# A change to a kernel

A Trainium2 kernel in raw Bass. Each change is traced through the code before it is run; then its result is given, and at the end why.

## The inputs

From the reference program:

~~~python
kernel_name = 'mk_adaln_d1_jaxref_r8_c681f4'
~~~

The reference program's inputs, by name, type and shape:

~~~text
L0_attn_x: float32 [8, 512, 128]
L0_attn_w_qkv: float32 [384, 128]
L0_attn_w_out: float32 [128, 128]
L0_attn_b_out: float32 [128]
L0_ffn_k0: bool [256, 512]
L0_ffn_k1: bool [512, 512]
L0_ffn_k2: bool [512, 128]
L0_ffn_s0: float32 []
L0_ffn_s1: float32 []
L0_ffn_s2: float32 []
L0_c: float32 [8, 128]
L0_wmod: float32 [128, 768]
~~~

## The kernel

This version passes the check below. Parts that the changes do not touch are left out, as marked.

~~~python
from contextlib import ExitStack
import numpy as np
import concourse.bass as bass
from concourse import mybir
F32 = mybir.dt.float32
BF16 = mybir.dt.bfloat16
U8 = mybir.dt.uint8
ALU = mybir.AluOpType
ACT = mybir.ActivationFunctionType
AX_X = mybir.AxisListType.X
P = 128
B = 8
S = 512
D = 128
H = 16
HD = D // H
QUAD = 4
NQ = H // QUAD
TB = S // P
HALF = 2 * S
F = 512
KC = F // P
PARTS = 3
NROW = PARTS * PARTS * HD
MROW = 96
EPS = 1e-5
TWO_ONES = float(np.array([0x3F803F80], np.uint32).view(np.float32)[0])
E_DMAS = PARTS + 1
SCALE = HD ** -0.5
PAIR = True
PATHS = "DVDVDVDVDVDVDVDV"
P_RING = 8
F_RING = 2
LAG = 2
def before(kinds, n):
    return sum(PATHS[m] in kinds for m in range(n + 1))
N_A = before("A", H - 1)
N_V = before("V", H - 1)
N_P = N_A + N_V
assert N_P % 2 == 0
MISC = [
    (0, "hT", 1), (1, "q", 1), (2, "k", 1), (3, "h2T", -2), (4, "l0_0", -2), (5, "l0_1", -2), (6, "l0_2", -2),
    (7, "l0_3", -2), (8, "v", 1), (9, "l1_0", -2), (10, "l1_1", -2), (11, "l1_2", -2), (12, "x1", -1),
    (13, "l1_3", -2), (14, "y", -2),
]
LONG = ("l1_0", "l1_1", "l1_2", "l1_3", "y")
STEP = {name: step for step, name, _ in MISC}
MISC_LAST = {
    B - 1: [(0, "h2T", -2), (1, "l0_0", -2), (2, "l0_1", -2), (3, "l0_2", -2), (4, "l0_3", -2), (5, "l1_0", -2),
            (6, "l1_1", -2), (7, "l1_2", -2), (8, "l1_3", -2), (9, "y", -2), (10, "x1", -1), (13, "h2T", -1),
            (14, "l0_0", -1), (15, "l0_1", -1)],
    B: [(0, "l0_2", -2), (0, "l0_3", -2), (6, "l1_0", -2), (7, "l1_1", -2), (8, "x1", -1), (9, "l1_2", -2),
        (10, "h2T", -1), (11, "l1_3", -2), (12, "y", -2)],
    B + 1: [(0, "l0_0", -2), (1, "l0_1", -2), (2, "l0_2", -2), (3, "l0_3", -2), (4, "l1_0", -2), (5, "l1_1", -2),
            (6, "l1_2", -2), (7, "l1_3", -2), (8, "y", -2)],
}
EVENTS = {
    "den_ln": (7, 1), "den_exp": (8, 0), "att": (8, 1, "pool"), "st2": (13, 0), "mv2": (14, 0), "rs2_ln": (14, 1),
    "rs2_exp": (15, 0), "x1n": (15, 0, "pool"),
}
EVENTS_LAST = {
    B - 1: {"st2": (11, 0), "mv2": (11, 1), "rs2_ln": (12, 0), "rs2_exp": (12, 1), "x1n": (12, 1, "dve")},
    B: {"den_ln": (7, 0), "den_exp": (7, 1), "att": (8, 0, "dve"), "st2": (8, 1), "mv2": (9, 0), "rs2_ln": (9, 0),
        "rs2_exp": (9, 0), "x1n": (9, 0, "dve")},
}
def misc_of(b):
    return MISC_LAST.get(b, MISC) if isinstance(b, int) else MISC
def event(b, name):
    return EVENTS_LAST.get(b, {}).get(name, EVENTS[name]) if isinstance(b, int) else EVENTS[name]
def live(beta):
    return not isinstance(beta, int) or 0 <= beta < B
def adaln_block(nc, x, w_qkv, w_out, b_out, k0, k1, k2, s0, s1, s2, c, wmod, out):
    x_t = x.rearrange("b (t p) d -> p (b t) d", p=P)
    parts_q = nc.dram_tensor("parts_q", (NQ, PARTS, QUAD * HD, S), BF16, kind="Internal").ap()
    parts_k = nc.dram_tensor("parts_k", (NQ, PARTS, QUAD * HD, S), BF16, kind="Internal").ap()
    gate_rows = nc.dram_tensor("gate_rows", (B, 3 * D), F32, kind="Internal").ap()
    out_t = out.rearrange("b (t p) d -> p (b t) d", p=P)
    with ExitStack() as ctx:
        def sb(name, shape, dt=F32):
            return ctx.enter_context(nc.sbuf_tensor(name, shape, dt))
        def sem(name):
            return ctx.enter_context(nc.semaphore(name))
        Z = ctx.enter_context(nc.psum_tensor("Z", [P, 2, HALF], F32))
        SA = ctx.enter_context(nc.psum_tensor("SA", [P, 2, S], F32))
        OP = ctx.enter_context(nc.psum_tensor("OP", [P, S], F32))
        MB = ctx.enter_context(nc.psum_tensor("MB", [P, S], F32))
        MB4 = MB[:, :].rearrange("p (t d) -> p t d", t=TB)
        QH = sb("QH", [P, H, S], BF16)
        KH = sb("KH", [P, H, S], BF16)
        prob = sb("prob", [P, P_RING, TB * S])
        cub = sb("cub", [P, F_RING, 2, HALF])
        sq = sb("sq", [P, 2, HALF])
        zc = sb("zc", [P, 2, S])
        Vq = sb("Vq", [P, TB, H, HD, 2])
        Vn = sb("Vn", [P, TB, H, HD])
        SQ = sb("SQ", [P, PARTS, S], BF16)
        SK = sb("SK", [P, PARTS, S], BF16)
# ... lines 98 to 102 left out
        OT = sb("OT", [P, 2, S])
# ... lines 104 to 112 left out
        gB = sb("gB", [P, D])
        x1 = sb("x1", [P, TB, D])
        x1k = sb("x1k", [P, TB, D])
        x1n = sb("x1n", [P, TB, D])
        h2T = sb("h2T", [P, S])
        hid = [sb("hid0", [P, KC, S]), sb("hid1", [P, KC, S])]
        y = sb("y", [P, TB, D])
# ... lines 120 to 131 left out
        rs1 = sb("rs1", [P, TB])
        st2 = sb("st2", [P, TB, 6])
        mv2 = sb("mv2", [P, TB, 2])
        rs2 = sb("rs2", [P, TB])
        epst = sb("epst", [P, 1])
# ... lines 137 to 192 left out
        s_a = sem("s_a")
        s_mx = sem("s_mx")
        s_mt = sem("s_mt")
        s_ms = sem("s_ms")
        s_mp = sem("s_mp")
        s_mrow = [sem(f"s_mrow{g}") for g in range(NQ)]
# ... lines 199 to 214 left out
        s_xn = sem("s_xn")
        s_st2 = sem("s_st2")
        s_mv2 = sem("s_mv2")
        s_ln2 = sem("s_ln2")
        s_rs2 = sem("s_rs2")
        s_x1n = sem("s_x1n")
        s_x1k = sem("s_x1k")
        s_dln = sem("s_dln")
        s_dinv = sem("s_dinv")
        s_att = sem("s_att")
        s_out = sem("s_out")
        def need(eng, s, n):
            if not isinstance(n, int) or n > 0:
                eng.wait_ge(s, n)
        def apart(eng, b):
            if not isinstance(b, int):
                eng.sem_inc(s_apart)
        def z_taken(eng, b, n, h):
            need(eng, s_cv, 2 * H * b + 2 * n + h + 1)
            if h == 0 and PATHS[n] == "A":
                need(eng, s_za, b * N_A + before("A", n))
            if h == 0 and PATHS[n] == "V":
                need(eng, s_zv, b * N_V + before("V", n))
        def cubic_ready(eng, b, n, h):
            need(eng, s_cv, 2 * H * b + 2 * n + h + 1)
            if h == 0 and PATHS[n] != "D":
                need(eng, s_cp, b * N_P + before("AV", n))
        def of_vector(n, h):
            return slice(S if h == 0 and PATHS[n] != "D" else 0, HALF)
        def quad_before(b, n):
            return (b, n // QUAD + 1) if n // QUAD < NQ - 1 else (b + 1, 0)
        tail = [(b, i) for b in (B, B + 1) for i in range(len(misc_of(b)))]
        BANKS = 5
        def bank_of(b, i):
            if not isinstance(b, int) or b < B:
                return MB[:, :], None
            k = tail.index((b, i))
            j = k % BANKS
            return (Z[:, (j - 1) // 2, (j - 1) % 2 * S:((j - 1) % 2 + 1) * S] if j else MB[:, :]), k
        def products_at(b, n):
            return [(name, b + off, bank_of(b, i)[0]) for i, (step, name, off) in enumerate(misc_of(b))
                    if step == n and live(b + off)]
        def batches(body):
            def run(eng):
                for b in range(-1, 3):
                    body(b)
                with eng.Fori(3, B - 2) as b:
                    body(b)
                for b in range(B - 2, B + 2):
                    body(b)
            return run
        def col(i, b):
            return mod[:, i, bass.ds(b, 1)]
        block = ctx.enter_context(nc.Block())
        def pe_setup(pe):
            pe.wait_ge(s_id, 2)
            pe.wait_ge(s_silu, 3)
            nc.tensor.transpose(MB[:, 0:B], c_sil, ident[0:B, 0:B]).then_inc(s_csT, 1)
            pe.wait_ge(ld_w, 3 * 16)
            for i in range(4):
                mm = nc.tensor.transpose(SA[:, 0, i * D:(i + 1) * D], w_rows[:, i, :], ident[:, :])
            mm.then_inc(s_wT, 1)
            pe.wait_ge(s_csil, 1)
            for n, i in enumerate((0, 1, 3, 4)):
                mm = nc.tensor.matmul(MB[:, 64 + n * B:64 + (n + 1) * B], wm[:, i * D:(i + 1) * D], csil,
                                 start=True, stop=True)
            mm.then_inc(s_modp, 1)
            for n, i in enumerate((2, 5)):
                mm = nc.tensor.matmul(SA[0:B, 1, n * D:(n + 1) * D], csil, wm[:, i * D:(i + 1) * D],
                                      start=True, stop=True)
            mm.then_inc(s_gatep, 1)
            pe.wait_ge(s_mod, 1)
            pe.wait_ge(s_wcp, 1)
        def misc_prev(b, i):
            while True:
                i, b = (i - 1, b) if i else (len(misc_of(b - 1)) - 1, b - 1)
                _, name, off = misc_of(b)[i]
                if live(b + off):
                    return name, b + off
                if isinstance(b, int) and b < -2:
                    return None
        def misc_product(pe, b, i, second=False):
            _, name, off = misc_of(b)[i]
            beta = b + off
            if not live(beta):
                return
            if not second:
                k = bank_of(b, i)[1]
                if k is None or k == 0:
                    prev = misc_prev(b, i)
                elif k < BANKS:
                    z_taken(pe, B - 1, H - 1, (k - 1) // 2)
                    prev = None
                else:
                    pb, pi = tail[k - BANKS]
                    prev = misc_of(pb)[pi][1], pb + misc_of(pb)[pi][2]
                if prev:
                    need(pe, s_taken[prev[0]], prev[1] + 1)
            bank = bank_of(b, i)[0]
            bank4 = bank.rearrange("p (t d) -> p t d", t=TB)
            if name == "hT":
                pe.wait_ge(s_xn, beta + 1)
                for t in range(TB):
                    mm = nc.tensor.transpose(bank4[:, t, :], xn[:, t, :], ident[:, :])
            elif name in "qk":
                pe.wait_ge(s_taken["hT"], beta + 1)
                mm = nc.tensor.matmul(bank, (wq if name == "q" else wk)[:, :], hT[:, :], start=True, stop=True)
            elif name == "v":
                for t in range(TB):
                    mm = nc.tensor.matmul(bank4[:, t, :], hT[:, t * P:(t + 1) * P], wv[:, :], start=True, stop=True)
            elif name == "x1":
                pe.wait_ge(s_att, beta + 1)
                pe.wait_ge(s_wog, beta + 1)
                for t in range(TB):
                    mm = nc.tensor.matmul(bank4[:, t, :], num[:, t * P:(t + 1) * P], woG[:, :], start=True, stop=True)
            elif name == "h2T":
                pe.wait_ge(s_x1n, beta + 1)
                for t in range(TB):
                    mm = nc.tensor.transpose(bank4[:, t, :], x1n[:, t, :], ident[:, :])
            elif name[:2] == "l0":
                pe.wait_ge(s_taken["h2T"], beta + 1)
                if isinstance(beta, int) and beta == 0:
                    pe.wait_ge(s_wts, 2)
                    pe.wait_ge(s_W0, 2)
                m = int(name[3])
                mm = nc.tensor.matmul(bank, W0[:, m * P:(m + 1) * P], h2T[:, :], start=True, stop=True)
            elif name[:2] == "l1":
                if not second:
                    for m in range(KC):
                        pe.wait_ge(s_taken[f"l0_{m}"], beta + 1)
                m = int(name[3])
                for kc in range(KC // 2, KC) if second else range(KC // 2):
                    mm = nc.tensor.matmul(bank, W1[:, kc, m * P:(m + 1) * P], hid[0][:, kc, :],
                                          start=(kc == 0), stop=(kc == KC - 1))
                if not second:
                    return
            elif name == "y":
                if not second:
                    pe.wait_ge(s_w2g, beta + 1)
                    for m in range(KC):
                        pe.wait_ge(s_taken[f"l1_{m}"], beta + 1)
                for t in range(TB // 2, TB) if second else range(TB // 2):
                    for kc in range(KC):
                        mm = nc.tensor.matmul(bank4[:, t, :], hid[1][:, kc, t * P:(t + 1) * P], W2G[:, kc, :],
                                              start=(kc == 0), stop=(kc == KC - 1))
                if not second:
                    return
            mm.then_inc(s_made[name], 1)
        def pe_batch(pe, b):
            def scores(b, n, h):
                if n == H:
                    b, n = b + 1, 0
                if not live(b):
                    return
                if n % QUAD == 0 and h == 0:
                    need(pe, s_mrow[n // QUAD], (b + 1) * PARTS * 16)
                if n:
                    z_taken(pe, b, n - 1, h)
                elif not isinstance(b, int) or b:
                    z_taken(pe, b - 1, H - 1, h)
                for t in range(2):
                    k0_ = (2 * h + t) * P
                    mm = nc.tensor.matmul(Z[:, h, t * S:(t + 1) * S], KH[:, n, k0_:k0_ + P], QH[:, n, :],
                                          start=True, stop=True)
                mm.then_inc(s_z, 1)
            def logits(n, qts):
                beta, g = (b, n // QUAD + 2) if n < 8 else (b + 1, n // QUAD - 2)
                if not live(beta):
                    return
                hh = QUAD * g + n % QUAD
                if n == 8 and qts[0] == 0 and isinstance(b, int) and b == -1:
                    pe.wait_ge(s_gate, 1)
                if n % QUAD == 0 and qts[0] == 0:
                    need(pe, s_qk[g], (beta + 1) * E_DMAS * 16)
                for qt in qts:
                    i = 64 * beta + TB * hh + qt
                    need(pe, s_mx, i - 1)
                    if n % QUAD == 0 and qt == TB - 1:
                        need(pe, s_ms, NQ * beta + g)
                    nc.tensor.matmul(SA[:, qt % 2, :], QH[0:MROW, hh, qt * P:(qt + 1) * P], KH[0:MROW, hh, :],
                                     start=True, stop=True).then_inc(s_a, 1)
            def maxima_across(n):
                beta, g = quad_before(b, n)
                if n % QUAD or not live(beta):
                    return
                follows = n != 8 or live(b + 1)
                pe.wait_ge(s_mx, TB * H * beta + TB * QUAD * (g + 1) + (2 if follows else 0))
                nc.tensor.transpose(SA[0:QUAD * TB, 1, 0:P], mx[:, g % 2, :], ident[:, :]).then_inc(s_mt, 1)
            def with_v(n):
                q = (n - LAG) // QUAD - 1
                tb = (n - LAG) % QUAD
                beta, g = (b, q) if q >= 0 else (b - 1, q + NQ)
                if not live(beta):
                    return
                if tb == 0:
                    need(pe, s_p, H * beta + QUAD * g + QUAD)
                    need(pe, s_vq, NQ * beta + g + 1)
                    need(pe, s_ot, NQ * beta + g)
                for j in range(QUAD):
                    hh = QUAD * g + j
                    mm = nc.tensor.matmul(OP[32 * j:32 * j + 2 * HD, :], Vq[:, tb, hh, :, :].rearrange("p d a -> p (d a)"),
                                          prob[:, hh % P_RING, tb * S:(tb + 1) * S],
                                          start=(tb == 0), stop=(tb == TB - 1), skip_group_check=True)
                mm.then_inc(s_pv, 1)
            for n in range(H):
                logits(n, (0, 1))
                with_v(n)
                scores(b, n + 1, 0)
                misc_at(pe, b, n, 0)
                logits(n, (2,))
                maxima_across(n)
# ... lines 426 to 428 left out
        def misc_at(pe, b, n, place):
            for i, m in enumerate(misc_of(b)):
                if m[0] == n and not place:
                    misc_product(pe, b, i)
                elif m[0] == n and m[1] in LONG:
                    misc_product(pe, b, i, second=True)
        @block.tensor
        def _(pe):
            pe_setup(pe)
            batches(lambda b: pe_batch(pe, b))(nc.tensor)
        def act_setup(act):
            nc.scalar.preload_act_table_set("natural_log_exp_and_others")
            act.wait_ge(ld_c, 16)
            nc.scalar.activation(c_exp, c_rows, ACT.Exp, scale=-1.0).then_inc(s_cexp, 1)
            act.wait_ge(s_eps, 1)
            act.wait_ge(s_mv1, 1)
            nc.scalar.activation(rs1[:, :], mv1[:, :, 1], ACT.Ln, bias=epst[:, 0:1]).then_inc(s_ln1, 1)
            act.wait_ge(s_ln1, 1)
            nc.scalar.activation(rs1[:, :], rs1[:, :], ACT.Exp, scale=-0.5).then_inc(s_rs1, 1)
            act.wait_ge(s_mod, 3)
        def act_batch(act, b):
            def from_z(n, h):
                if not live(b):
                    return
                i = 2 * H * b + 2 * n + h
                need(act, s_z, i + 1)
                if h == 0 and PATHS[n] == "A":
                    k = before("AV", n) - 1
                    need(act, s_cp, b * N_P + k - 1)
                    nc.scalar.activation(zc[:, k % 2, :], Z[:, h, 0:S], ACT.Copy).then_inc(s_za, 1)
                part = of_vector(n, h)
                need(act, s_cv, i - 1)
                nc.scalar.activation(sq[:, h, part], Z[:, h, part], ACT.Square).then_inc(s_sq, 1)
            def log_of(n):
                beta, m = (b, n - 1) if n else (b - 1, H - 1)
                if live(beta):
                    cubic_ready(act, beta, m, 0)
                    cubic_ready(act, beta, m, 1)
                    nc.scalar.activation(cub[:, m % F_RING], cub[:, m % F_RING], ACT.Ln, scale=-1.0,
                                         bias=2.0).then_inc(s_ln, 1)
            def exp_of(n):
                beta, m = (b, n - 1) if n else (b - 1, H - 1)
                if live(beta):
                    need(act, s_ln, H * beta + m + 1)
                    if isinstance(beta, int) and beta == 0 and m == 0:
                        act.wait_ge(s_wts, 2)
                        act.wait_ge(s_W0, 2)
                        act.wait_ge(s_gw, 16)
                    need(act, s_pv, QUAD * (NQ * beta + m // QUAD - 1))
                    nc.scalar.activation(prob[:, m % P_RING, :], cub[:, m % F_RING].rearrange("p a n -> p (a n)"),
                                         ACT.Exp, scale=-1.0).then_inc(s_p, 1)
            def misc(n, place):
                def at(step, where, beta):
                    return (n, place) == (step, where) and live(beta)
                for name, beta, bank in products_at(b, n) if place else ():
                    if name == "hT":
                        act.wait_ge(s_made["hT"], beta + 1)
                        need(act, s_made["v"], beta)
                        nc.scalar.activation(hT[:, :], bank, ACT.Identity, scale=col(1, beta), bias=col(0, beta))\
                            .then_inc(s_taken["hT"], 1)
                    if name in "qk":
                        act.wait_ge(s_made[name], beta + 1)
                        need(act, s_parts[name], beta * PARTS * 16)
                        nc.scalar.activation((SQ if name == "q" else SK)[:, 0, :], bank, ACT.Copy,
                                             scale=SCALE if name == "q" else 1.0).then_inc(s_part1, 1)
                    if name == "h2T":
                        act.wait_ge(s_made["h2T"], beta + 1)
                        need(act, s_made["l0_3"], beta)
                        nc.scalar.activation(h2T[:, :], bank, ACT.Identity, scale=col(3, beta), bias=col(2, beta))\
                            .then_inc(s_taken["h2T"], 1)
                if at(*event(b, "den_ln"), b - 1):
                    for g in range(2):
                        act.wait_ge(s_gat[g], b * (NQ // 2) * QUAD * 16)
                    nc.scalar.activation(den, den, ACT.Ln).then_inc(s_dln, 1)
                if at(*event(b, "den_exp"), b - 1):
                    act.wait_ge(s_dln, b)
                    nc.scalar.activation(den, den, ACT.Exp, scale=-1.0).then_inc(s_dinv, 1)
                if at(9, 0, b + 2):
                    act.wait_ge(s_mv1, b + 3)
                    need(act, s_xn, b + 2)
                    nc.scalar.activation(rs1[:, :], mv1[:, :, 1], ACT.Ln, bias=epst[:, 0:1]).then_inc(s_ln1, 1)
                if at(9, 1, b + 2):
                    act.wait_ge(s_ln1, b + 3)
                    nc.scalar.activation(rs1[:, :], rs1[:, :], ACT.Exp, scale=-0.5).then_inc(s_rs1, 1)
                if at(*event(b, "rs2_ln"), b - 1):
                    act.wait_ge(s_mv2, b)
                    need(act, s_x1n, b - 1)
                    nc.scalar.activation(rs2[:, :], mv2[:, :, 1], ACT.Ln, bias=epst[:, 0:1]).then_inc(s_ln2, 1)
                if at(*event(b, "rs2_exp"), b - 1):
                    act.wait_ge(s_ln2, b)
                    nc.scalar.activation(rs2[:, :], rs2[:, :], ACT.Exp, scale=-0.5).then_inc(s_rs2, 1)
# ... lines 520 to 527 left out
        def _(act):
            act_setup(act)
            batches(lambda b: act_batch(act, b))(nc.scalar)
        def dve_setup(dve):
# ... lines 532 to 551 left out
            dve.wait_ge(s_csT, 1)
            nc.vector.tensor_copy(csil, MB[:, 0:B]).then_inc(s_csil, 1)
            dve.wait_ge(s_wT, 1)
            for i, w in enumerate((wq, wk)):
                nc.vector.tensor_copy(w[:, :].rearrange("p (g d j) -> p g d j", g=NQ, d=HD),
                                      SA[:, 0, i * D:(i + 1) * D].rearrange("p (g j d) -> p g d j", g=NQ, d=HD))
            nc.vector.tensor_copy(wv[:, :], SA[:, 0, 2 * D:3 * D])
            nc.vector.tensor_copy(wo[:, :], SA[:, 0, 3 * D:4 * D]).then_inc(s_wcp, 1)
            dve.wait_ge(s_modp, 1)
            M4 = MB[:, 64:64 + 4 * B].rearrange("p (i b) -> p i b", i=4)
            nc.vector.tensor_copy(mod[:, :, :], M4).then_inc(s_mod, 1)
            dve.wait_ge(s_mod, 1)
            for i in (1, 3):
                nc.vector.tensor_scalar(mod[:, i, :], mod[:, i, :], 1.0, None, ALU.add).then_inc(s_mod, 1)
        def dve_gates(dve):
            dve.wait_ge(s_gatep, 1)
            nc.vector.tensor_copy(g_in, SA[0:B, 1, 0:2 * D]).then_inc(s_gate, 1)
            dve.wait_ge(s_gate, 1)
            nc.vector.tensor_scalar(g_sign, g_in, 0.0, 2.0, ALU.is_ge, ALU.mult)
            nc.vector.tensor_scalar(g_abs, g_in, -1.0, None, ALU.mult).then_inc(s_gate, 1)
            dve.wait_ge(s_gate, 2)
            nc.vector.tensor_tensor(g_abs, g_abs, g_in, ALU.max).then_inc(s_gate, 1)
            dve.wait_ge(s_gate, 3)
            nc.vector.tensor_scalar(g_abs, g_abs, 0.25, None, ALU.max)
            nc.vector.tensor_scalar(g_sign, g_sign, -1.0, None, ALU.add).then_inc(s_gate, 1)
            dve.wait_ge(s_gate, 4)
            nc.vector.tensor_tensor(g_sign, g_sign, g_abs, ALU.mult).then_inc(s_gate, 1)
            dve.wait_ge(s_gate, 5)
            dve.wait_ge(ld_s, 4 * 16)
            nc.vector.tensor_scalar(g_row[:, 0:D], g_sign[:, 0:D], 1.0, None, ALU.mult)
            nc.vector.tensor_tensor(g_row[:, D:2 * D], g_sign[:, 0:D], bo8, ALU.mult)
            nc.vector.tensor_scalar(g_row[:, 2 * D:3 * D], g_sign[:, D:2 * D], sv[0:B, 2:3], None, ALU.mult)\
                .then_inc(s_gate, 1)
            nc.vector.tensor_scalar(sv[:, 0:2], sv[:, 0:2], 2.0, None, ALU.mult).then_inc(s_sv, 1)
            nc.vector.memset(OP[:, :], 0.0)
            dve.wait_ge(s_sv, 1)
            dve.wait_ge(ld_k, 3 * 16)
            nc.vector.tensor_tensor(W0[:, :], k0u[:, 0, :], k0u[:, 1, :], ALU.subtract).then_inc(s_W0, 1)
            dve.wait_ge(s_W0, 1)
            nc.vector.tensor_scalar(W0[:, :], W0[:, :], 2.0, None, ALU.mult).then_inc(s_W0, 1)
        def dve_batch(dve, b):
            def from_z(n, h):
                if not live(b):
                    return
                if h == 0 and PATHS[n] == "V":
                    k = before("AV", n) - 1
                    need(dve, s_z, 2 * H * b + 2 * n + 1)
                    need(dve, s_cp, b * N_P + k - 1)
                    nc.vector.tensor_copy(zc[:, k % 2, :], Z[:, h, 0:S]).then_inc(s_zv, 1)
                need(dve, s_sq, 2 * H * b + 2 * n + h + 1)
                need(dve, s_p, H * b + n + 1 - F_RING)
                part = of_vector(n, h)
                nc.vector.scalar_tensor_tensor(cub[:, n % F_RING, h, part], sq[:, h, part], 3.0, Z[:, h, part],
                                               ALU.add, ALU.mult).then_inc(s_cv, 1)
            def maxima(n, qts):
                beta, g = (b, n // QUAD + 2) if n < 8 else (b + 1, n // QUAD - 2)
                if not live(beta):
                    return
                j = n % QUAD
                i = TB * H * beta + TB * (QUAD * g + j) + qts[0]
                need(dve, s_a, i + len(qts))
                if j == 0 and qts[0] == 0:
                    need(dve, s_mt, NQ * beta + g - 1)
                nc.vector.tensor_reduce(mx[:, g % 2, j * TB + qts[0]:j * TB + qts[-1] + 1],
                                        SA[:, qts[0] % 2:qts[-1] % 2 + 1, :], AX_X, ALU.max).then_inc(s_mx, len(qts))
            def take_maxima(n):
                beta, g = quad_before(b, n)
                if n % QUAD or not live(beta):
                    return
                i = NQ * beta + g
                dve.wait_ge(s_mt, i + 1)
                need(dve, s_mp, 4 * i)
                nc.vector.tensor_scalar(ms[:, :], SA[0:QUAD * TB, 1, 0:P], -1.0, -1.0, ALU.mult, ALU.add)\
                    .then_inc(s_ms, 1)
            def relu_of(name, beta, bank):
                layer, m = int(name[1]), int(name[3])
                dve.wait_ge(s_made[name], beta + 1)
                last = "l1_3" if layer == 0 else "y"
                if m == 0:
                    need(dve, s_made[last], beta)
                nc.vector.tensor_scalar(hid[layer][:, m, :], bank, sv[:, layer:layer + 1], 0.0, ALU.mult, ALU.max)\
                    .then_inc(s_taken[name], 1)
            def misc(n, place):
                def at(step, where, beta):
                    return (n, place) == (step, where) and live(beta)
                if n % QUAD == (LAG + QUAD - 1) % QUAD and place == 1:
                    q = (n - LAG) // QUAD - 1
                    beta, g = (b, q) if q >= 0 else (b - 1, q + NQ)
                    if live(beta):
                        i = NQ * beta + g
                        dve.wait_ge(s_pv, QUAD * (i + 1))
                        need(dve, s_gat[g % 2], (2 * beta + g // 2) * QUAD * 16)
                        nc.vector.tensor_copy(OT[:, g % 2, :], OP[:, :]).then_inc(s_ot, 1)
                if at(6, 0, b + 2):
                    dve.wait_ge(s_xa, 16 * (b + 3))
                    for t in range(TB):
                        bn = nc.vector.bn_stats(st1[:, t, :], xa[:, t, :])
                    bn.then_inc(s_st1, 1)
                if at(7, 1, b + 2):
                    dve.wait_ge(s_st1, b + 3)
                    need(dve, s_xn, b + 2)
                    apart(dve, b)
                    for t in range(TB):
                        bn = nc.vector.bn_aggr(mv1[:, t, :], st1[:, t, :])
                    bn.then_inc(s_mv1, 1)
                if at(*event(b, "st2"), b - 1):
                    dve.wait_ge(s_taken["x1"], b)
                    for t in range(TB):
                        bn = nc.vector.bn_stats(st2[:, t, :], x1[:, t, :])
                    bn.then_inc(s_st2, 1)
                if at(*event(b, "mv2"), b - 1):
                    dve.wait_ge(s_st2, b)
                    need(dve, s_x1n, b - 1)
                    apart(dve, b)
                    for t in range(TB):
                        bn = nc.vector.bn_aggr(mv2[:, t, :], st2[:, t, :])
                    bn.then_inc(s_mv2, 1)
                if at(*event(b, "att")[:2], b - 1) and event(b, "att")[2] == "dve":
                    dve.wait_ge(s_dinv, b)
                    nc.vector.tensor_tensor(num, num, den, ALU.mult).then_inc(s_att, 1)
                if at(*event(b, "x1n")[:2], b - 1) and event(b, "x1n")[2] == "dve":
                    dve.wait_ge(s_rs2, b)
                    need(dve, s_made["h2T"], b - 1)
                    for t in range(TB):
                        last = nc.vector.tensor_scalar(x1n[:, t, :], x1[:, t, :], mv2[:, t, 0:1], rs2[:, t:t + 1],
                                                       ALU.subtract, ALU.mult)
                    last.then_inc(s_x1n, 1)
            def take_products(n, long):
                for name, beta, bank in products_at(b, n):
                    if (name in LONG) != long:
                        continue
                    bank4 = bank.rearrange("p (t d) -> p t d", t=TB)
                    if name in "qk":
                        i = "qk".index(name)
                        dve.wait_ge(s_part1, 2 * beta + i + 1)
                        need(dve, s_part3, 2 * (beta - 1) + i + 1)
                        nc.vector.scalar_tensor_tensor(rem[:, i, :], bank, (SCALE, 1.0)[i], (SQ, SK)[i][:, 0, :],
                                                       ALU.mult, ALU.subtract).then_inc(s_taken[name], 1)
                    elif name[0] == "l":
                        relu_of(name, beta, bank)
                    elif name == "x1":
                        dve.wait_ge(s_made["x1"], beta + 1)
                        dve.wait_ge(s_xbg, beta + 1)
                        need(dve, s_x1k, beta)
                        need(dve, s_x1n, beta)
                        nc.vector.tensor_tensor(x1[:, :, :], bank4, xb[:, :, :], ALU.add).then_inc(s_taken["x1"], 1)
                    elif name == "v":
                        dve.wait_ge(s_made["v"], beta + 1)
                        need(dve, s_vq, NQ * beta)
                        nc.vector.tensor_copy(Vn[:, :, :, :].rearrange("p t h d -> p t (h d)"), bank4)\
                            .then_inc(s_taken["v"], 1)
                    elif name == "y":
                        dve.wait_ge(s_made["y"], beta + 1)
                        need(dve, s_x1k, beta + 1)
                        need(dve, s_out, 16 * beta)
                        nc.vector.tensor_tensor(y[:, :, :], bank4, x1k[:, :, :], ALU.add).then_inc(s_taken["y"], 1)
            for n in range(H):
                from_z(n, 0)
                if n:
                    take_products(n - 1, long=True)
                if PAIR and not (isinstance(b, int) and b == -1):
                    maxima(n, (0, 1))
                else:
                    maxima(n, (0,))
                    maxima(n, (1,))
                misc(n, 0)
                from_z(n, 1)
                take_maxima(n)
                if PAIR and n % QUAD and not (isinstance(b, int) and b == -1):
                    maxima(n, (2, 3))
                else:
                    maxima(n, (2,))
                    maxima(n, (3,))
                take_products(n, long=False)
                misc(n, 1)
                if n == 5 and isinstance(b, int) and b == -1:
                    dve_gates(dve)
        @block.vector
        def _(dve):
            dve_setup(dve)
            batches(lambda b: dve_batch(dve, b))(nc.vector)
        def pool_setup(pool):
            nc.gpsimd.memset(ident[:, :], 0.0).then_inc(s_id, 1)
            pool.wait_ge(s_id, 1)
            nc.gpsimd.affine_select(out=ident[:, :], in_=ident[:, :], compare_op=ALU.not_equal, fill=1.0, base=0,
                                    pattern=[[-1, P]], channel_multiplier=1).then_inc(s_id, 1)
            for t in (QH, KH):
                nc.gpsimd.memset(t[:, :, :].bitcast(F32), 0.0).then_inc(s_one, 1)
            pool.wait_ge(s_one, 2)
            nc.gpsimd.memset(KH[MROW:MROW + PARTS, :, :].bitcast(F32), TWO_ONES).then_inc(s_one, 1)
            pool.wait_ge(s_one, 3)
            nc.gpsimd.memset(Vq[:, :, :, :, :], 1.0).then_inc(s_one, 1)
            pool.wait_ge(ld_k, 3 * 16)
            nc.gpsimd.tensor_scalar(W1[:, :, :], k1u, 2.0, -1.0, ALU.mult, ALU.add).then_inc(s_wts, 1)
            nc.gpsimd.tensor_scalar(W2[:, :, :], k2u, 2.0, -1.0, ALU.mult, ALU.add).then_inc(s_wts, 1)
        def pool_batch(pool, b):
            def from_z(n):
                if not live(b) or PATHS[n] == "D":
                    return
                k = before("AV", n) - 1
                if PATHS[n] == "A":
                    need(pool, s_za, b * N_A + before("A", n))
                else:
                    need(pool, s_zv, b * N_V + before("V", n))
                need(pool, s_p, H * b + n + 1 - F_RING)
                zz, cc = zc[:, k % 2, :], cub[:, n % F_RING, 0, 0:S]
                nc.gpsimd.tensor_tensor(cc, zz, zz, ALU.mult).then_inc(s_q1, 1)
                need(pool, s_q1, 2 * (b * N_P + k) + 1)
                apart(pool, b)
                nc.gpsimd.tensor_scalar(cc, cc, 1.0, 3.0, ALU.mult, ALU.add).then_inc(s_q1, 1)
                need(pool, s_q1, 2 * (b * N_P + k) + 2)
                nc.gpsimd.tensor_tensor(cc, cc, zz, ALU.mult).then_inc(s_cp, 1)
            def normalise(beta, src, mv, rs, dst, s_rs, s_free, s_done, free):
                pool.wait_ge(s_rs, beta + 1)
                need(pool, s_free, free)
                apart(pool, beta)
                for t in range(TB):
                    last = nc.gpsimd.tensor_scalar(dst[:, t, :], src[:, t, :], mv[:, t, 0:1], rs[:, t:t + 1],
                                                   ALU.subtract, ALU.mult)
                last.then_inc(s_done, 1)
            def v_in(beta, g):
                if live(beta):
                    i = NQ * beta + g
                    pool.wait_ge(s_taken["v"], beta + 1)
                    need(pool, s_pv, QUAD * (i + 1 - NQ))
                    apart(pool, beta)
                    hs = slice(QUAD * g, QUAD * (g + 1))
                    nc.gpsimd.tensor_copy(Vq[:, :, hs, :, 0], Vn[:, :, hs, :]).then_inc(s_vq, 1)
            def misc(n, place):
                def at(step, where, beta):
                    return (n, place) == (step, where) and live(beta)
                for i, (name, dst) in enumerate((("q", SQ), ("k", SK))):
                    if at(STEP[name] + 1, 0, b + 1):
                        k = 2 * (b + 1) + i + 1
# ... lines 786 to 792 left out
                if n % QUAD == 1 and place == 0:
                    beta, gg = quad_before(b, n - 1)
                    if live(beta):
                        k = 4 * (NQ * beta + gg)
                        pool.wait_ge(s_ms, NQ * beta + gg + 1)
                        need(pool, s_mrow[(gg - 1) % NQ], (beta + (gg > 0)) * PARTS * 16)
                        apart(pool, b)
# ... lines 800 to 819 left out
                if at(6, 1, b - 1):
                    pool.wait_ge(s_gA, 16 * b)
                    need(pool, s_made["x1"], b - 1)
                    nc.gpsimd.tensor_tensor(woG[:, :], wo[:, :], gA[:, 0:D], ALU.mult).then_inc(s_wog, 1)
                if at(6, 1, b - 1):
# ... lines 825 to 830 left out
                if at(0, 0, b - 2) :
                    pool.wait_ge(s_taken["x1"], b - 1)
                    need(pool, s_taken["y"], b - 2)
                    apart(pool, b)
                    nc.gpsimd.tensor_scalar(x1k[:, :, :], x1[:, :, :], 1.0, 0.0, ALU.mult, ALU.add).then_inc(s_x1k, 1)
                if at(*event(b, "x1n")[:2], b - 1) and event(b, "x1n")[2] == "pool":
                    normalise(b - 1, x1, mv2, rs2, x1n, s_rs2, s_made["h2T"], s_x1n, b - 1)
                if (n, place) == (3, 1):
                    v_in(b, 2)
# ... lines 840 to 849 left out
        def _(pool):
            pool_setup(pool)
            batches(lambda b: pool_batch(pool, b))(nc.gpsimd)
        def sp_setup(sp):
            sp.dma_start(xa[:, :, :], x_t[:, 0:TB, :]).then_inc(s_xa, 16)
            sp.dma_start(c_rows, c).then_inc(ld_c, 16)
            sp.dma_start(w_rows[:, 0:3, :], w_qkv.rearrange("(k p) d -> p k d", p=P)).then_inc(ld_w, 16)
            sp.dma_start(wm, wmod).then_inc(ld_w, 16)
            sp.dma_start(w_rows[:, 3, :], w_out).then_inc(ld_w, 16)
            for i, s in enumerate((s0, s1, s2)):
                sp.dma_start(sv[:, i:i + 1], s.partition_broadcast(P)).then_inc(ld_s, 16)
            sp.dma_start(bo8, b_out.partition_broadcast(B)).then_inc(ld_s, 16)
            sp.dma_start(k0u, k0.rearrange("(a p) n -> p a n", p=P)).then_inc(ld_k, 16)
            sp.dma_start(k1u, k1.rearrange("(a p) n -> p a n", p=P)).then_inc(ld_k, 16)
            sp.dma_start(k2u, k2.rearrange("(a p) n -> p a n", p=P)).then_inc(ld_k, 16)
        def sp_need(sp, b, s, n):
            need(sp, s, n)
            apart(sp, b)
        def sp_batch(sp, b):
            for g in range(NQ):
                if g == 0 and live(b - 1):
                    if isinstance(b, int) and b == 1:
                        sp.wait_ge(s_gw, 16)
                    sp_need(sp, b, s_xbg, b - 1)
# ... lines 874 to 877 left out
                if g == 1 and live(b + 1):
                    sp_need(sp, b, s_qk[NQ - 1], (b + 1) * E_DMAS * 16)
                    for i, (src, dst) in enumerate(((SQ, parts_q), (SK, parts_k))):
                        for a in range(PARTS):
                            if a < 2:
                                sp_need(sp, b, s_part3 if a else s_part1, 2 * (b + 1) + i + 1)
                            sp.dma_start(dst[:, a], src[:, a, :]).then_inc(s_parts["qk"[i]], 16)
                beta, gg = (b, NQ - 1) if g == 0 else (b + 1, g - 1)
                if live(beta):
                    sp_need(sp, b, s_z, 2 * QUAD * (NQ * (beta - 1) + gg + 1))
                    if isinstance(beta, int) and beta == 0 and gg == 0:
                        sp.wait_ge(s_one, 3)
                    heads = slice(QUAD * gg, QUAD * gg + QUAD)
                    if g == 1:
                        sp_need(sp, b, s_parts["q"], (beta + 1) * PARTS * 16)
                    for a in range(PARTS):
                        r = a * PARTS * HD
                        rows = parts_q[gg, a].rearrange("(d j) s -> d (j s)", d=HD)
                        sp.dma_start(QH[r:r + PARTS * HD, heads, :], rows.partition_broadcast(PARTS)).then_inc(s_qk[gg], 16)
                    if g == 1:
                        sp_need(sp, b, s_parts["k"], (beta + 1) * PARTS * 16)
                    rows = parts_k[gg].rearrange("c (d j) s -> (c d) (j s)", d=HD)
                    sp.dma_start(KH[0:NROW, heads, :], rows.partition_broadcast(PARTS)).then_inc(s_qk[gg], 16)
                if g == 2 and isinstance(b, int) and b == -1:
                    sp.wait_ge(s_gate, 6)
                    sp.dma_start(gate_rows, g_row).then_inc(s_gw, 16)
# ... lines 904 to 906 left out
                if g == 0 and live(b - 1):
                    sp_need(sp, b, s_taken["x1"], b - 1)
                    sp.dma_start(xb[:, :, :], x_t[:, bass.ds((b - 1) * TB, TB), :]).then_inc(s_xb, 16)
                beta, gg = (b, g + 1) if g < NQ - 1 else (b + 1, 0)
                if live(beta):
                    sp_need(sp, b, s_mp, 4 * (NQ * beta + gg + 1))
                    for a in range(PARTS):
                        sp.dma_start(QH[MROW + a:MROW + a + 1, QUAD * gg:QUAD * gg + QUAD, :], mp[:, a, :])\
                            .then_inc(s_mrow[gg], 16)
                beta, gg = (b, g - 2) if g >= 2 else (b - 1, g + 2)
                if live(beta):
                    sp_need(sp, b, s_ot, NQ * beta + gg + 1)
                    if gg == 0:
                        sp_need(sp, b, s_made["x1"], beta)
                    for j in range(QUAD):
                        r = 32 * gg + HD * j
# ... lines 923 to 927 left out
        def _(sp):
            sp_setup(sp)
            batches(lambda b: sp_batch(sp, b))(nc.sync)
            sp.wait_ge(s_out, 16 * B)
_INS = ["L0_attn_x", "L0_attn_w_qkv", "L0_attn_w_out", "L0_attn_b_out", "L0_ffn_k0", "L0_ffn_k1", "L0_ffn_k2",
        "L0_ffn_s0", "L0_ffn_s1", "L0_ffn_s2", "L0_c", "L0_wmod"]
def kernel(**inputs):
    import numpy as np
    import concourse.bacc as bacc
    from concourse.bass_utils import run_bass_kernel_spmd
    nc = bacc.Bacc("TRN2", target_bir_lowering=False, num_devices=1)
    arrays, args = {}, []
    for name in _INS:
# ... lines 941 to 944 left out
        args.append(nc.dram_tensor(name, a.shape, mybir.dt.from_np(a.dtype), kind="ExternalInput").ap())
    out = nc.dram_tensor("out", (B, S, D), F32, kind="ExternalOutput").ap()
# ... lines 947 to 950 left out
~~~

## The check

Each version is built for the chip and then run in the instruction-level simulator with its race detector on. The run must end, and the outputs must be finite and agree with the reference within bounds. A version can fail by a data race, a semaphore race, a deadlock, NaN or inf, wrong values, a read of memory that it has not written, or a refusal by the build. The simulator fills memory that was never written with NaN and refuses most reads of bytes that still belong to an earlier tile.

## Change 1, to the kernel above

~~~diff
--- before.py
+++ after.py
@@ -27,8 +27,7 @@
 TWO_ONES = float(np.array([0x3F803F80], np.uint32).view(np.float32)[0])
 E_DMAS = PARTS + 1
 SCALE = HD ** -0.5
-PAIR = True
-PATHS = "DVDVDVDVDVDVDVDV"
+PATHS = "DVAVVAAVVAAVDAAV"
 P_RING = 8
 F_RING = 2
 LAG = 2
@@ -47,10 +46,9 @@
 STEP = {name: step for step, name, _ in MISC}
 MISC_LAST = {
     B - 1: [(0, "h2T", -2), (1, "l0_0", -2), (2, "l0_1", -2), (3, "l0_2", -2), (4, "l0_3", -2), (5, "l1_0", -2),
-            (6, "l1_1", -2), (7, "l1_2", -2), (8, "l1_3", -2), (9, "y", -2), (10, "x1", -1), (13, "h2T", -1),
-            (14, "l0_0", -1), (15, "l0_1", -1)],
-    B: [(0, "l0_2", -2), (0, "l0_3", -2), (6, "l1_0", -2), (7, "l1_1", -2), (8, "x1", -1), (9, "l1_2", -2),
-        (10, "h2T", -1), (11, "l1_3", -2), (12, "y", -2)],
+            (6, "l1_1", -2), (7, "l1_2", -2), (8, "l1_3", -2), (9, "x1", -1), (9, "y", -2), (12, "h2T", -1),
+            (13, "l0_0", -1), (13, "l0_1", -1), (14, "l0_2", -1), (14, "l0_3", -1), (15, "l1_0", -1)],
+    B: [(0, "l1_1", -2), (6, "l1_2", -2), (7, "l1_3", -2), (8, "x1", -1), (9, "y", -2), (10, "h2T", -1)],
     B + 1: [(0, "l0_0", -2), (1, "l0_1", -2), (2, "l0_2", -2), (3, "l0_3", -2), (4, "l1_0", -2), (5, "l1_1", -2),
             (6, "l1_2", -2), (7, "l1_3", -2), (8, "y", -2)],
 }
@@ -59,7 +57,7 @@
     "rs2_exp": (15, 0), "x1n": (15, 0, "pool"),
 }
 EVENTS_LAST = {
-    B - 1: {"st2": (11, 0), "mv2": (11, 1), "rs2_ln": (12, 0), "rs2_exp": (12, 1), "x1n": (12, 1, "dve")},
+    B - 1: {"st2": (10, 0), "mv2": (10, 1), "rs2_ln": (11, 0), "rs2_exp": (11, 0), "x1n": (11, 1, "dve")},
     B: {"den_ln": (7, 0), "den_exp": (7, 1), "att": (8, 0, "dve"), "st2": (8, 1), "mv2": (9, 0), "rs2_ln": (9, 0),
         "rs2_exp": (9, 0), "x1n": (9, 0, "dve")},
 }
@@ -243,17 +241,22 @@
             return slice(S if h == 0 and PATHS[n] != "D" else 0, HALF)
         def quad_before(b, n):
             return (b, n // QUAD + 1) if n // QUAD < NQ - 1 else (b + 1, 0)
-        tail = [(b, i) for b in (B, B + 1) for i in range(len(misc_of(b)))]
-        BANKS = 5
+        tail = [(b, i) for b in (B - 1, B, B + 1) for i, (step, _, _) in enumerate(misc_of(b))
+                if b > B - 1 or step > 8]
+        BANKS = 3
         def bank_of(b, i):
-            if not isinstance(b, int) or b < B:
+            if not isinstance(b, int) or (b, i) not in tail:
                 return MB[:, :], None
             k = tail.index((b, i))
-            j = k % BANKS
-            return (Z[:, (j - 1) // 2, (j - 1) % 2 * S:((j - 1) % 2 + 1) * S] if j else MB[:, :]), k
+            return (SA[:, k % BANKS - 1, :] if k % BANKS else MB[:, :]), k
         def products_at(b, n):
             return [(name, b + off, bank_of(b, i)[0]) for i, (step, name, off) in enumerate(misc_of(b))
                     if step == n and live(b + off)]
+        def logits_bank(b, beta, h, qt):
+            pair = (TB * h + qt) // 2
+            if isinstance(b, int) and b == -1 and pair % 3:
+                return Z[:, pair % 3 - 1, :].rearrange("p (t s) -> p t s", t=2)
+            return SA
         def batches(body):
             def run(eng):
                 for b in range(-1, 3):
@@ -303,7 +306,7 @@
                 if k is None or k == 0:
                     prev = misc_prev(b, i)
                 elif k < BANKS:
-                    z_taken(pe, B - 1, H - 1, (k - 1) // 2)
+                    pe.wait_ge(s_ms, NQ * B)
                     prev = None
                 else:
                     pb, pi = tail[k - BANKS]
@@ -368,6 +371,8 @@
                     return
                 if n % QUAD == 0 and h == 0:
                     need(pe, s_mrow[n // QUAD], (b + 1) * PARTS * 16)
+                if isinstance(b, int) and b == 0 and n == 0:
+                    pe.wait_ge(s_mx, 2 * QUAD * TB - 4 + 2 * h)
                 if n:
                     z_taken(pe, b, n - 1, h)
                 elif not isinstance(b, int) or b:
@@ -388,10 +393,13 @@
                     need(pe, s_qk[g], (beta + 1) * E_DMAS * 16)
                 for qt in qts:
                     i = 64 * beta + TB * hh + qt
-                    need(pe, s_mx, i - 1)
+                    if isinstance(b, int) and b == -1:
+                        need(pe, s_mx, i // 2 * 2 - 4)
+                    else:
+                        need(pe, s_mx, i - 1)
                     if n % QUAD == 0 and qt == TB - 1:
                         need(pe, s_ms, NQ * beta + g)
-                    nc.tensor.matmul(SA[:, qt % 2, :], QH[0:MROW, hh, qt * P:(qt + 1) * P], KH[0:MROW, hh, :],
+                    nc.tensor.matmul(logits_bank(b, beta, hh, qt)[:, qt % 2, :], QH[0:MROW, hh, qt * P:(qt + 1) * P], KH[0:MROW, hh, :],
                                      start=True, stop=True).then_inc(s_a, 1)
             def maxima_across(n):
                 beta, g = quad_before(b, n)
@@ -613,7 +621,8 @@
                 if j == 0 and qts[0] == 0:
                     need(dve, s_mt, NQ * beta + g - 1)
                 nc.vector.tensor_reduce(mx[:, g % 2, j * TB + qts[0]:j * TB + qts[-1] + 1],
-                                        SA[:, qts[0] % 2:qts[-1] % 2 + 1, :], AX_X, ALU.max).then_inc(s_mx, len(qts))
+                                        logits_bank(b, beta, QUAD * g + j, qts[0])[:, qts[0] % 2:qts[-1] % 2 + 1, :],
+                                        AX_X, ALU.max).then_inc(s_mx, len(qts))
             def take_maxima(n):
                 beta, g = quad_before(b, n)
                 if n % QUAD or not live(beta):
@@ -676,7 +685,7 @@
                         last = nc.vector.tensor_scalar(x1n[:, t, :], x1[:, t, :], mv2[:, t, 0:1], rs2[:, t:t + 1],
                                                        ALU.subtract, ALU.mult)
                     last.then_inc(s_x1n, 1)
-            def take_products(n, long):
+            def take_products(b, n, long):
                 for name, beta, bank in products_at(b, n):
                     if (name in LONG) != long:
                         continue
@@ -708,21 +717,19 @@
             for n in range(H):
                 from_z(n, 0)
                 if n:
-                    take_products(n - 1, long=True)
-                if PAIR and not (isinstance(b, int) and b == -1):
-                    maxima(n, (0, 1))
-                else:
-                    maxima(n, (0,))
-                    maxima(n, (1,))
+                    take_products(b, n - 1, long=True)
+                elif isinstance(b, int) and b == B:
+                    take_products(b - 1, H - 1, long=True)
+                maxima(n, (0, 1))
                 misc(n, 0)
                 from_z(n, 1)
                 take_maxima(n)
-                if PAIR and n % QUAD and not (isinstance(b, int) and b == -1):
+                if n % QUAD:
                     maxima(n, (2, 3))
                 else:
                     maxima(n, (2,))
                     maxima(n, (3,))
-                take_products(n, long=False)
+                take_products(b, n, long=False)
                 misc(n, 1)
                 if n == 5 and isinstance(b, int) and b == -1:
                     dve_gates(dve)
~~~

### Trace

1. Hunks in order.
 - `PAIR` goes; `PATHS` becomes "DVAVVAAVVAAVDAAV" (`zc`, `cub`, `s_za`, `s_zv`, `s_cp`).
 - `MISC_LAST[B-1]` and `[B]` are rescheduled: `x1` before `y` at step 9, `l1_0` at step 15.
 - `EVENTS_LAST[B-1]` moves one step earlier.
 - `tail` now starts in batch 7 after step 8; three banks: MB, SA0, SA1.
 - `logits_bank` puts batch -1 logits in SA, Z[:,0], Z[:,1].
 - `misc_product`: k=1,2 wait on `s_ms` instead of `z_taken`.
 - `scores`: new `s_mx` wait for b=0, n=0.
 - `logits`: new `s_mx` threshold and bank in batch -1.
 - `maxima`: same bank function.
 - `take_products` takes b, with an extra call at b=B, n=0; `maxima` pairs also in batch -1.

2. Path counts. A: 2,5,6,9,10,13,14 = 7. V: 1,3,4,7,8,11,15 = 7. `N_P` = 14, so the assert holds and `k % 2` keeps its parity across batches. The printed ACT, PE and Pool code names `s_za`; its creation falls in omitted lines.

3. Can ACT and DVE overwrite `zc` too early now that both write it? Item k waits `s_cp >= b*N_P + k - 1`, which is completion of item k-2, the last reader of that slot. That reader had waited for its own writer through `s_za` or `s_zv`. For head 5 (k=4), slot 0 last held k=2 (head 3, written by DVE); ACT waits `s_cp` of 3 in batch 0. Both the write order and the read order are closed.

4. Z in path A: ACT copies Z[:,0,0:S]; `of_vector` gives square and cubic only S:HALF. `z_taken` waits `s_za` at `b*N_A + before("A", n)` plus `s_cv`, so PE cannot overwrite an unread half. ACT's copy uses bank 0 while DVE is in bank 1 or in Z[:,1]. For D at head 12, `cub` slot 0 was last filled partly by Pool for head 10. DVE waits `s_p >= 16b+11`, the exp of head 10, which had waited on `cubic_ready`.

5. Can denser Pool work make a cycle? Pool head n waits for ACT or DVE step n, and for `s_p` of head n-2. ACT head n waits for Pool item k-2, an older head, and `log_of(n)` waits for head n-1. Each edge points backward or to the same step in one direction. The order inside a Pool step and the `mp` pieces are in omitted lines, so their interplay with head 4 or 8 (formerly D) cannot be checked.

6. Batch -1 logits. Live only for n=8..15, beta 0, i=0..31, pairs 0..15. Pair p waits `s_mx >= 2p-4`; pair p-3, the same bank pair, finishes at 2(p-3)+2 = 2p-4. Pair 3 (SA) waits 2, pair 4 (Z[:,0]) waits 4, pair 15 (SA) waits 26. DVE calls the function with `qts[0]`, in the same pair, and the same b, so both sides pick the same bank. The rearranged Z half is [P,2,512], one bank for each t, and each matmul stays in one bank.

7. The transpose at n=12 goes to SA[:,1]. PE waits `s_mx >= 16+2` = 18. Pair 8 (i=16,17) is in Z[:,1], pair 6 was SA's previous user and ended at 14, and i=18 has gone to SA[:,0]. i=19 goes to SA[:,1] only after `need(pe, s_ms, 1)`. DVE runs `maxima(12,(0,1))` to reach 18, then `take_maxima`, then (2,) and (3,). No cycle and no overwrite.
   At n=8, `s_gate >= 1` has released the gate product in SA[:,1] before pair 0.

8. Z handover. At batch -1, n=15, `scores(b,16,0)` becomes b=0, n=0 and waits 28. The last Z[:,0] pair is 13, done at 28. The h=1 half waits 30; the last Z[:,1] pair is 14, done at 30, and its logits were issued earlier in step 15. Batch 0 logits i=32 waits 31 and i=33 waits 32; pair 15 in SA is read in one instruction adding 2. Closed. The call for h=1 is in omitted lines, but DVE reaches 30 without it.

9. Paired maxima in batch -1: (0,1) waits `s_a >= i+2`. PE issues both before anything that depends on them, since pair p needs only pair p-3. No cycle.

10. Tail list. k0 x1 MB, k1 y SA0, k2 h2T SA1, k3 l0_0 MB, k4 l0_1 SA0, k5 l0_2 SA1, k6 l0_3 MB, k7 l1_0 SA0, k8 l1_1 SA1, k9 l1_2 MB, k10 l1_3 SA0, k11 x1 SA1, k12 y MB, k13 h2T SA0, k14 l0_0 SA1, up to k22 y SA0.
   Is SA free at k1? Logits of batch 7 stop at n=7 (beta 8 is dead). `maxima_across(8)` waits `s_mx >= 512`, and `take_maxima(8)` brings `s_ms` to 4·7+3+1 = 32 = `NQ * B`. k1 and k2 wait for exactly that.

11. k0 uses `misc_prev`: l1_3 of beta 5, `s_taken >= 6`, reached at the start of DVE step 9. From k3 on the wait is for the taker of k-3: k4 waits y>=6, k5 h2T>=7 (ACT), k10 l1_0>=7, k14 x1>=8. Since the Trainium skill's PSUM page makes any two engines in one bank and quadrant an error, these waits matter; each is a completion count of the last reader. The split l1_0 at step 15 has no other matmul between its halves, so nothing clears its bank's bits between them.

12. x1 before y at step 9. PE waits `s_att >= 7` (Pool (8,1), after ACT (8,0)) and `s_wog` (Pool (6,1)). Does either need y of beta 5? The printed waits do not; the W2G write is in omitted lines. DVE then takes x1 at the end of step 9: `s_x1k >= 6` came in Pool batch 7 (0,0), `s_x1n >= 6` in batch 6. y is taken at step 10.

13. Events of batch 7: st2 (10,0) after x1 taken; mv2 (10,1); ln and exp (11,0), printed in that order, with `s_ln2 >= 7` between; x1n DVE (11,1) waits `s_rs2 >= 7`; h2T PE 12; ACT (12,1); l0_0 PE 13. Each precedes its consumer. l0_2 and l0_3 are taken at DVE step 14, and l1_0 at PE 15 waits all four.

14. Is l1_0 of step 15 ever taken? Long products are taken at n-1, so step 15 has none in its own batch. `elif isinstance(b, int) and b == B: take_products(b - 1, H - 1, long=True)` does it, from the batch 7 bank. l1_1 (batch 8, step 0) is taken at n=1. `hid[0]` m=0 waits l1_3>=6, `hid[1]` m=0 waits y>=6, both past.

15. Batch 8: l1_2 step 6, l1_3 step 7 (taken step 8), x1 step 8 waits l1_1 taken and att 8 (DVE (8,0)); y step 9 waits l1_2 taken; h2T step 10 waits l1_3 taken and x1n 8 from DVE (9,0). x1k of beta 7 waits `s_taken["y"] >= 7`. Every product of beta 6 and 7 appears once. Batch 9 repeats the same chain over three banks.

16. Weighing. No fault found on printed lines. The riskiest new access is the batch -1 logits in Z followed by head 0's scores, closed by `pe.wait_ge(s_mx, 2 * QUAD * TB - 4 + 2 * h)`. The remaining doubt is a deadlock through omitted Pool lines. The forecast is a pass.

Verdict before the run: it passes the check (chance of passing: 84 in 100).

### Result

The version passed the check.

## Why change 1 passed

A near version deadlocked:

~~~text
DeadlockException: Deadlock detected!
simulate(): machine quiescent with 22 timeline(s) still parked — deadlock:
  core 0 I-147: parked on SemWait { wait: SyncWait { sync_type: semaphore, id: 139, ant_name: Some("s_mx"), wait_mode: sem_ge_imm, wait_value: Some(32), wait_reg: None }, receive_overhead_ns: 29 }
  core 0 I-2968: parked on SemWait { wait: SyncWait { sync_type: semaphore, id: 128, ant_name: Some("s_z"), wait_mode: sem_ge_imm, wait_value: Some(1), wait_reg: None }, receive_overhead_ns: 8 }
[cut]
~~~

From that version to this one:

~~~diff
--- before.py
+++ after.py
@@ -373,5 +373,5 @@
                     need(pe, s_mrow[n // QUAD], (b + 1) * PARTS * 16)
                 if isinstance(b, int) and b == 0 and n == 0:
-                    pe.wait_ge(s_mx, 2 * QUAD * TB)
+                    pe.wait_ge(s_mx, 2 * QUAD * TB - 4 + 2 * h)
                 if n:
                     z_taken(pe, b, n - 1, h)
~~~

The easiest place to break is the handover of Z from batch -1 logits to head 0's scores. `logits_bank` puts pairs 1, 4, 7, 10, 13 in Z[:,0] and 2, 5, 8, 11, 14 in Z[:,1]. `s_mx` reaches 2·13+2 = 28 once pair 13 is reduced and 30 once pair 14 is. `pe.wait_ge(s_mx, 2 * QUAD * TB - 4 + 2 * h)` asks for exactly 28 and 30, so each half is free before the scores overwrite it.

The near version asked for `2 * QUAD * TB` = 32. At step 15 the PE body runs `logits(n, (0, 1))`, then `scores(b, n + 1, 0)`, then `logits(n, (2,))`. At the wait only i = 28 and 29 of head 7 are issued, so DVE can reach 30. The last two increments need i = 30 and 31, queued behind the wait. The message shows I-147 parked on `s_mx` >= 32, likely this PE wait. I-2968, parked on `s_z` >= 1, is likely ACT waiting for the first scores. Pair 15 lies in SA, so 32 protected nothing in Z.

The deciding rule comes from the code: one queue runs in program order, and the increments sat behind the wait. The message confirms it.

On a chip. No chip run of this version is shown, and a pass in the simulator leaves that open.

The trace in hindsight. The forecast was right. Step 8 decided it: pair 13 done at 28, pair 14 at 30, and pair 15 in SA, which is why a wait for 32 was not needed. It did not point out that `logits(n, (2,))` comes after `scores(b, n + 1, 0)`, the order that makes 32 fatal. 

The pass settles, for the simulator, step 5's open doubt about denser Pool work and the `mp` pieces, and step 12's about the W2G write. Step 2 (creation of `s_za`), step 5, step 8 (the call for h=1) and step 12 rested partly on left-out lines.

To carry over. When a PSUM buffer is lent to another product and taken back by a semaphore count, compute the count of the last reader of each half, and check that every increment up to it comes from work issued before the wait on the same queue.
